# A change to a kernel

A Trainium2 kernel in raw Bass. Each change is traced through the code before it is run; then its result is given, and at the end why.

## The inputs

From the reference program:

~~~python
kernel_name = 'mk_gnn_resnorm_d2_gnn_r64_6af5fe'
~~~

The reference program's inputs, by name, type and shape:

~~~text
x: float32 [512, 128]
src: int32 [16896]
dst: int32 [16896]
edge_type_3: int32 [16896]
edge_weight: float32 [16896]
L0_gnn_conv1_wih: float32 [512, 128]
L0_gnn_conv1_whh: float32 [512, 128]
L0_gnn_conv1_bih: float32 [512]
L0_gnn_conv1_bhh: float32 [512]
L0_gnn_conv1_wl: float32 [128, 128]
L0_gnn_conv1_bl: float32 [128]
L0_gnn_conv1_wr: float32 [128, 128]
L0_gnn_conv2_wih: float32 [512, 128]
L0_gnn_conv2_whh: float32 [512, 128]
L0_gnn_conv2_bih: float32 [512]
L0_gnn_conv2_bhh: float32 [512]
L0_gnn_conv2_wl: float32 [128, 128]
L0_gnn_conv2_bl: float32 [128]
L0_gnn_conv2_wr: float32 [128, 128]
L1_gnn_weight: float32 [3, 128, 128]
~~~

## The kernel

This version passes the check below. Parts that the changes do not touch are left out, as marked.

~~~python
from contextlib import ExitStack
import numpy as np
import concourse.bass as bass
from concourse import mybir
F32 = mybir.dt.float32
F16 = mybir.dt.float16
I32 = mybir.dt.int32
ACT = mybir.ActivationFunctionType
ALU = mybir.AluOpType
P = 128
H_SCALE = 2.0 ** 8
W_SCALE = 2.0 ** 7
G_SCALE = H_SCALE * W_SCALE
EPS = 1e-5
LO = 32
WARM = 6
GATE_I, GATE_F, GATE_G, GATE_O = range(4)
BANKS = ((GATE_I, GATE_F), (GATE_G, GATE_O))
def build_program(nc, x, src, rel, turned_x, src_by_step, step_columns, src_cols, rel_cols, dst_cols, norm_cols,
                  turned_wih, turned_whh, turned_lin, bih, bhh, bl, rgcn_w, out):
    N, C = x.shape
    E = src.shape[0]
    T = E // N
    NR = rgcn_w.shape[0]
    K = N // P
    G = 4 * C
    HN = N // 2
    UN = 4
    IT = (T - 1) // UN
    SPAN = (T - 1) // 2
    DIRECT = (1, 1 + SPAN)
    DEEP = 5
    RUNS = (SPAN - 1) // DEEP
    SLOTS = DEEP * K
    fetched = [(l, t) for l in range(2) for t in range(1, T) if t not in DIRECT]
    TILES = E // P
    NPE, NG = 4, 8
    NM = NPE + NG
    GR = NM // 2
    BLOCKS = TILES // NM
    PT = BLOCKS * NPE
    GT = BLOCKS * NG
    AHEAD = 4
    NB = NR * K
    assert C == P and RUNS * DEEP == SPAN - 1 and TILES == PT + GT and N == G and NM == NB and NM <= SLOTS
    gate_table = [nc.dram_tensor(f"gate_table{l}", (N, 2 * G), F16, kind="Internal").ap() for l in range(2)]
    msg_table = nc.dram_tensor("msg_table", (N, NR * C), F32, kind="Internal").ap()
    msg_rows = msg_table.rearrange("n (r c) -> (n r) c", c=C)
    code_table = nc.dram_tensor("code_table", (PT, P), F16, kind="Internal").ap()
    with ExitStack() as ctx:
        early = ctx.enter_context(ExitStack())
        def sb_early(name, shape, dt):
            return early.enter_context(nc.sbuf_tensor(name, shape, dt))
        def sb(name, shape, dt):
            return ctx.enter_context(nc.sbuf_tensor(name, shape, dt))
        def sem(name):
            return ctx.enter_context(nc.semaphore(name))
        def pair(name):
            return [sem(f"{name}_{h}") for h in range(2)]
        gates = ctx.enter_context(nc.psum_tensor("gates", [P, 2, 2, 2 * HN], F32))
        work = ctx.enter_context(nc.psum_tensor("work", [P, 4, 512], F32))
        gate_bank = [gates[:, b // 2, b % 2, :] for b in range(4)]
        table_bank = [[gate_bank[2], gate_bank[3], work[:, 2, :], work[:, 3, :]],
                      [work[:, 0, :], work[:, 1, :], work[:, 3, :], gate_bank[2]]]
        sum_bank = [work[:, b, 0:HN] for b in (3, 2)]
        whhT = [sb_early(f"whhT{l}", [P, G], F32) for l in range(2)]
        lin_in = sb_early("lin_in", [P, 4, C], F32)
        src0_in = sb_early("src0_in", [P, N], I32)
        src_direct = sb_early("src_direct", [P, 2, N], I32)
        src_direct16 = sb_early("src_direct16", [P, 2, N], F16)
        bias_in = sb_early("bias_in", [1, 2, 2, G], F32)
        bias_sum = sb_early("bias_sum", [1, 2, G], F32)
        early.close()
        code_onehot = sb("code_onehot", [P, 2, NB, NPE * P], F16)
        msg_hi = sb("msg_hi", [P, AHEAD, GR, C], F16)
        x_nodes = sb("x_nodes", [P, K, C], F32)
        bias_parts = sb("bias_parts", [LO + 1, 2, G], F16)
        bl1_col = sb("bl1_col", [P, 1], F32)
        bl2_row = sb("bl2_row", [1, C], F32)
        rgcn_sb = sb("rgcn_sb", [P, NR, C], F32)
        src_steps = sb("src_steps", [P, T, K], I32)
        src_edges = sb("src_edges", [P, GT], I32)
        rel_edges = sb("rel_edges", [P, GT], I32)
        msg_index = sb("msg_index", [P, GT], I32)
        src_tiles = sb("src_tiles", [PT, P], I32)
        rel_tiles = sb("rel_tiles", [PT, P], I32)
        code_tiles = sb("code_tiles", [PT, P], F16)
        dst_edges = sb("dst_edges", [P, TILES], I32)
        norm_edges = sb("norm_edges", [P, TILES], F32)
        dst_f = sb("dst_f", [P, TILES], F32)
        ident = sb("ident", [P, P], F32)
        ident_scaled = sb("ident_scaled", [P, P], F16)
        ones_row = sb("ones_row", [1, P], F32)
        ones16 = sb("ones16", [LO + 1, P], F16)
        zeros16 = sb("zeros16", [P, 512], F16)
        node_iota_i = sb("node_iota_i", [P, N], I32)
        node_iota = sb("node_iota", [P, N], F16)
        block_iota_i = sb("block_iota_i", [P, NB], I32)
        block_iota = sb("block_iota", [P, NB], F32)
        xT = sb("xT", [P, N], F32)
        wihT = [sb(f"wihT{l}", [P, G], F32) for l in range(2)]
        whh_hi = [sb(f"whh_hi{l}", [P, G], F16) for l in range(2)]
        whh_lo = [sb(f"whh_lo{l}", [P, G], F16) for l in range(2)]
        linT = sb("linT", [P, 4, C], F32)
        src0_row = sb("src0_row", [P, N], F16)
        src_onehot = sb("src_onehot", [P, 3, K, N], F16)
        table_sb = sb("table_sb", [P, K, 2, G], F16)
# ... lines 108 to 115 left out
        h_full = sb("h_full", [P, 2, HN], F32)
        h_hi = sb("h_hi", [P, 2, HN], F16)
        h_lo = sb("h_lo", [P, 2, HN], F16)
        h1T = sb("h1T", [P, N], F32)
        y = sb("y", [P, K, C], F32)
        stats = sb("stats", [P, K, 6], F32)
        mean_var = sb("mean_var", [P, K, 2], F32)
        var_eps = sb("var_eps", [P, K], F32)
        std = sb("std", [P, K], F32)
        rstd = sb("rstd", [P, K], F32)
        x2 = sb("x2", [P, K, C], F32)
        x2T = sb("x2T", [P, N], F32)
        table2_sb = sb("table2_sb", [P, K, NR * C], F32)
        table2_hi = sb("table2_hi", [P, K, NR * C], F16)
        table2_lo = sb("table2_lo", [P, K, NR * C], F16)
        edge_rows = sb("edge_rows", [P, 2, NG, C], F32)
        msg_full = sb("msg_full", [P, 2, GR, C], F32)
        msg_lo = sb("msg_lo", [P, AHEAD, GR, C], F16)
# ... lines 134 to 136 left out
        result = sb("result", [P, K, C], F32)
        x_loaded = sem("x_loaded")
# ... lines 139 to 144 left out
        bl_loaded = sem("bl_loaded")
        rgcn_loaded = sem("rgcn_loaded")
        nodes_loaded = sem("nodes_loaded")
# ... lines 148 to 174 left out
        o_ready = pair("o_ready")
# ... lines 176 to 180 left out
        h_lo_ready = pair("h_lo_ready")
        sage_done = sem("sage_done")
        h1T_ready = sem("h1T_ready")
        ln = sem("ln")
        ln_std = sem("ln_std")
        x2_ready = sem("x2_ready")
        x2_turned = sem("x2_turned")
        x2T_ready = sem("x2T_ready")
        msg_projected = sem("msg_projected")
        msg_taken = sem("msg_taken")
        msg_stored = sem("msg_stored")
        table2_hi_ready = sem("table2_hi_ready")
        table2_lo_ready = sem("table2_lo_ready")
        edge_rows_in = [[sem(f"edge_rows_in{b}_{n}") for n in range(NG)] for b in range(2)]
# ... lines 195 to 202 left out
        agg_turned = sem("agg_turned")
        result_ready = sem("result_ready")
        result_stored = sem("result_stored")
        def tiles_of(c):
            by_pe, by_pool = [(True, n) for n in range(NPE)], [(False, n) for n in range(NG)]
            return by_pe + by_pool if c else by_pool + by_pe
        def edge_column(c, m):
            by_pe, n = tiles_of(c)[m]
            column = c * NPE + n if by_pe else PT + c * NG + n
            return slice(column, column + 1)
        def gathered(c, n):
            return gate_bank[2 * (c % 2) + n // 2][:, n % 2 * C:(n % 2 + 1) * C]
        def groups():
            return ((k, *divmod(k, 2)) for k in range(2 * BLOCKS))
        def steps_done(l, t):
            return l * T + t + 1
        def store_half(engine, h):
            engine.wait_ge(result_ready, 2 * (h + 1))
            engine.dma_start(out[h * HN:(h + 1) * HN, :].rearrange("(k p) c -> p k c", p=P),
                             result[:, 2 * h:2 * (h + 1), :]).then_inc(result_stored, 16)
        block = ctx.enter_context(nc.Block())
        @block.sync
        def _(sp):
            def store_chunk(l, k):
                sp.wait_ge(table_lo, l * K + k + 1)
                sp.dma_start(gate_table[l][k * P:(k + 1) * P, :],
                             table_sb[:, k, :, :].rearrange("p a g -> p (a g)")).then_inc(table_stored, 16)
            sp.dma_start(xT[:, :], turned_x).then_inc(x_loaded, 16)
            sp.dma_start(src0_in[:, :], src_by_step[0, :].partition_broadcast(P)).then_inc(src0_loaded, 16)
            sp.dma_start(bias_in[:, 0, 0, :], bih[0].rearrange("(a g) -> a g", a=1)).then_inc(bias_loaded[0], 16)
            sp.dma_start(src_steps[:, :, :], step_columns).then_inc(src_loaded, 16)
            sp.dma_start(whhT[0][:, :], turned_whh[0]).then_inc(whh_loaded[0], 16)
            sp.dma_start(lin_in[:, :, :], turned_lin).then_inc(lin_loaded, 16)
            for e, t in enumerate(DIRECT):
                sp.dma_start(src_direct[:, e, :], src_by_step[t, :].partition_broadcast(P)
                             ).then_inc(src_direct_loaded, 16)
            sp.dma_start(wihT[1][:, :], turned_wih[1]).then_inc(wih_loaded[1], 16)
            sp.dma_start(whhT[1][:, :], turned_whh[1]).then_inc(whh_loaded[1], 16)
            sp.dma_start(bias_in[:, 1, 0, :], bih[1].rearrange("(a g) -> a g", a=1)).then_inc(bias_loaded[1], 16)
            sp.dma_start(bias_in[:, 1, 1, :], bhh[1].rearrange("(a g) -> a g", a=1)).then_inc(bias_loaded[1], 16)
            sp.dma_start(bl1_col[:, :], bl[0].rearrange("(p a) -> p a", a=1)).then_inc(bl_loaded, 16)
            sp.dma_start(bl2_row[:, :], bl[1].rearrange("(a c) -> a c", a=1)).then_inc(bl_loaded, 16)
            for k in range(K):
                store_chunk(0, k)
            sp.dma_start(rgcn_sb[:, :, :], rgcn_w.rearrange("r i o -> i r o")).then_inc(rgcn_loaded, 16)
            sp.dma_start(x_nodes[:, :, :], x.rearrange("(k p) c -> p k c", p=P)).then_inc(nodes_loaded, 16)
            for buf, a in ((src_tiles, src), (rel_tiles, rel)):
                sp.dma_start(buf[:, :], a[0:PT * P].rearrange("(t p) -> t p", p=P)).then_inc(edges_loaded, 16)
            for buf, a in ((src_edges, src_cols[:, PT:]), (rel_edges, rel_cols[:, PT:]),
                           (dst_edges, dst_cols), (norm_edges, norm_cols)):
                sp.dma_start(buf[:, :], a).then_inc(edges_loaded, 16)
            sp.wait_ge(code_computed, 1)
            sp.dma_start(code_table, code_tiles[:, :]).then_inc(code_stored, 16)
            sp.wait_ge(code_stored, 16)
            for c in range(BLOCKS):
                sp.wait_ge(h_full_ready[0], T // 4 + 2 * c)
                sp.dma_start(code[:, c * NPE * P:(c + 1) * NPE * P],
                             code_table[c * NPE:(c + 1) * NPE, :].rearrange("t p -> (t p)").partition_broadcast(P)
                             ).then_inc(code_loaded, 16)
            for k in range(K):
                store_chunk(1, k)
            for k in range(K):
                sp.wait_ge(msg_taken, k + 1)
                sp.dma_start(msg_table[k * P:(k + 1) * P, :], table2_sb[:, k, :]).then_inc(msg_stored, 16)
            store_half(sp, 0)
            sp.wait_ge(result_stored, 32)
        @block.gpsimd
        def _(pool):
            pool.memset(ident[:, :], 0.0).then_inc(ident_ready, 1)
            pool.wait_ge(ident_ready, 1)
            pool.affine_select(out=ident[:, :], in_=ident[:, :], compare_op=ALU.not_equal, fill=1.0, base=0,
                               pattern=[[-1, P]], channel_multiplier=1).then_inc(ident_ready, 1)
            pool.iota(node_iota_i[:, :], pattern=[[1, N]], base=0, channel_multiplier=0).then_inc(iota_ready, 1)
            pool.iota(block_iota_i[:, :], pattern=[[P, NB]], base=0, channel_multiplier=1).then_inc(iota_ready, 1)
            pool.wait_ge(iota_ready, 2)
            pool.tensor_copy(block_iota[:, :], block_iota_i[:, :]).then_inc(iota_ready, 1)
            pool.wait_ge(src_loaded, 16)
            for turn, (l, t) in enumerate(fetched):
                j = turn % DEEP
                if turn == 0 or fetched[turn - 1][0] != l:
                    pool.wait_ge(table_stored, 16 * K * (l + 1))
                if turn >= DEEP:
                    pool.wait_ge(gates1[1], steps_done(*fetched[turn - DEEP]))
                for k in range(K):
                    pool.indirect_dma_start(
                        rows[:, j * K + k, :, :].rearrange("p a g -> p (a g)"), None, gate_table[l],
                        bass.IndirectOffsetOnAxis(src_steps[:, t, k:k + 1], axis=0)
                        ).then_inc(rows_in[j * K + k], 16)
            pool.wait_ge(edge_ready, 2)
            pool.wait_ge(msg_stored, 16 * K)
            for c in range(BLOCKS):
                if c >= 1:
                    pool.wait_ge(pe_gathered, c * NPE)
                for n in range(NG):
                    if c >= 2:
                        pool.wait_ge(msg_full_ready, (c - 2) * NM + tiles_of(c - 2).index((False, n)) + 1)
                    pool.indirect_dma_start(
                        edge_rows[:, c % 2, n, :], None, msg_rows,
                        bass.IndirectOffsetOnAxis(msg_index[:, c * NG + n:c * NG + n + 1], axis=0)
                        ).then_inc(edge_rows_in[c % 2][n], 16)
        @block.scalar
        def _(act):
# ... lines 305 to 307 left out
            def table_parts(l):
                if l == 1:
                    act.wait_ge(table_stored, 16 * K)
                for k in range(K):
                    act.wait_ge(projected, l * K + k + 1)
                    act.activation(table_sb[:, k, 0, :], table_bank[l][k], ACT.Copy).then_inc(table_hi, 1)
            table_parts(0)
            def tanh_of_cell(h, counted):
                act.wait_ge(c_ready[h], counted)
                act.activation(tanh_c[:, h, :], cell[:, h, :], ACT.Tanh).then_inc(tanh_ready[h], 1)
            def high_of_h(h, counted):
                act.wait_ge(h_full_ready[h], counted)
                act.activation(h_hi[:, h, :], h_full[:, h, :], ACT.Copy).then_inc(h_hi_ready[h], 1)
            def gates_i_f(h, counted, scale):
                act.wait_ge(gates0[h], counted)
                act.activation(act_if[:, h, :], gates[:, h, 0, :], ACT.Sigmoid, scale=scale).then_inc(if_ready[h], 1)
            def gate_g(h, counted, scale):
                act.wait_ge(gates1[h], counted)
                act.activation(act_g[:, h, :], gates[:, h, 1, 0:HN], ACT.Tanh, scale=scale).then_inc(g_ready[h], 1)
            def gate_o(h, scale):
                act.activation(act_o[:, h, :], gates[:, h, 1, HN:], ACT.Sigmoid, scale=scale).then_inc(o_ready[h], 1)
            for l in range(2):
                gates_i_f(0, l * T + 1, 1.0)
# ... lines 331 to 334 left out
                if l == 0:
                    act.wait_ge(lin_loaded, 16)
                    for a, scale in enumerate((1 / H_SCALE, 1.0) * 2):
                        act.activation(linT[:, a, :], lin_in[:, a, :], ACT.Copy, scale=scale).then_inc(lin_ready, 1)
                gates_i_f(1, l * T + 1, 1.0)
                gate_g(1, l * T + 1, 1.0)
# ... lines 341 to 354 left out
                        tanh_of_cell(1, now)
                def sage_relu(h):
                    act.wait_ge(sage_done, h + 1)
                    act.activation(h1T[:, h * HN:(h + 1) * HN], work[:, 2, h * HN:(h + 1) * HN], ACT.Relu,
                                   bias=bl1_col[:, :]).then_inc(h1T_ready, 1)
                if l == 0:
                    act.wait_ge(bl_loaded, 32)
                    sage_relu(0)
                    sage_relu(1)
                    table_parts(1)
            act.preload_act_table(ACT.Sqrt)
            def norm_std(which):
                act.wait_ge(ln, which * (2 * K + 4) + 2 * K + 3)
                act.activation(std[:, :], var_eps[:, :], ACT.Sqrt).then_inc(ln_std, 1)
            norm_std(0)
            for k in range(K):
                act.wait_ge(x2_turned, k + 1)
                act.activation(x2T[:, k * P:(k + 1) * P], work[:, k, 0:P], ACT.Copy).then_inc(x2T_ready, 1)
            for k in range(0, K, 2):
                act.wait_ge(msg_projected, k + 1)
                if k >= 2:
                    act.wait_ge(msg_taken, k)
                act.activation(table2_sb[:, k, :], gate_bank[k][:, 0:NR * C], ACT.Copy).then_inc(msg_taken, 1)
            for k in range(K):
                act.wait_ge(msg_taken, k + 1)
                act.activation(table2_hi[:, k, :], table2_sb[:, k, :], ACT.Copy).then_inc(table2_hi_ready, 1)
            for k, c, g in groups():
                if k >= 2:
                    act.wait_ge(msg_lo_ready, k - 1)
                for m in range(g * GR, (g + 1) * GR):
# ... lines 385 to 389 left out
                    act.activation(msg_full[:, k % 2, m - g * GR, :], gathered(c, n) if by_pe else edge_rows[:, c % 2, n, :],
                                   ACT.Copy, scale=norm_edges[:, edge_column(c, m)]).then_inc(msg_full_ready, 1)
                if k >= AHEAD:
                    act.wait_ge(msg_free, k - AHEAD + 1)
                act.wait_ge(msg_full_ready, (k + 1) * GR)
                act.activation(msg_hi[:, k % AHEAD, :, :], msg_full[:, k % 2, :, :], ACT.Copy).then_inc(msg_hi_ready, 1)
            act.wait_ge(msg_free, 2 * BLOCKS)
            for h in range(2):
# ... lines 398 to 402 left out
        def _(dve):
            def split_whh(l):
                dve.wait_ge(whh_loaded[l], 16)
                dve.tensor_scalar(whh_hi[l][:, :], whhT[l][:, :], W_SCALE, None,
                                  op0=ALU.mult).then_inc(whh_ready, 1)
                dve.wait_ge(whh_ready, 2 * l + 1)
                dve.scalar_tensor_tensor(whh_lo[l][:, :], whhT[l][:, :], W_SCALE, whh_hi[l][:, :],
                                         op0=ALU.mult, op1=ALU.subtract).then_inc(whh_ready, 1)
            def table_parts(l):
                for k in range(K):
                    dve.wait_ge(table_hi, l * K + k + 1)
                    dve.tensor_tensor(table_sb[:, k, 1, :], table_bank[l][k], table_sb[:, k, 0, :],
                                      ALU.subtract).then_inc(table_lo, 1)
            def split_bias(l):
                dve.wait_ge(bias_loaded[l], 32)
                dve.tensor_tensor(bias_sum[:, l, :], bias_in[:, l, 0, :], bias_in[:, l, 1, :],
                                  ALU.add).then_inc(bias_ready, 1)
                dve.wait_ge(bias_zeroed, 1)
                dve.wait_ge(bias_ready, 3 * l + 1)
                dve.tensor_copy(bias_parts[0:1, l, :], bias_sum[:, l, :]).then_inc(bias_ready, 1)
                dve.wait_ge(bias_ready, 3 * l + 2)
                dve.tensor_tensor(bias_parts[LO:LO + 1, l, :], bias_sum[:, l, :], bias_parts[0:1, l, :],
                                  ALU.subtract).then_inc(bias_ready, 1)
            dve.memset(zeros16[:, :], 0.0).then_inc(warm_ready, 1)
            dve.memset(ones16[:, :], 1.0)
            dve.memset(bias_parts[:, :, :], 0.0).then_inc(bias_zeroed, 1)
            dve.memset(ones_row[:, :], 1.0)
            split_bias(0)
            dve.wait_ge(src0_loaded, 16)
            dve.tensor_copy(src0_row[:, :], src0_in[:, :]).then_inc(src0_row_ready, 1)
            dve.wait_ge(iota_ready, 3)
            dve.wait_ge(src0_row_ready, 1)
            for b in range(K):
                dve.tensor_scalar(src_onehot[:, 0, b, :], src0_row[:, :], block_iota[:, b:b + 1], None,
                                  op0=ALU.is_equal).then_inc(src0_ready, 1)
            dve.wait_ge(ident_ready, 2)
            dve.tensor_scalar(ident_scaled[:, :], ident[:, :], G_SCALE, None, op0=ALU.mult).then_inc(ident16_ready, 1)
            table_parts(0)
            def direct_onehot(e):
                for b in range(K):
                    ins = dve.tensor_scalar(src_onehot[:, 1 + e, b, :], src_direct16[:, e, :], block_iota[:, b:b + 1],
                                            G_SCALE, op0=ALU.is_equal, op1=ALU.mult)
                ins.then_inc(direct_ready[e], 1)
# ... lines 446 to 449 left out
            def prepare_edges():
                dve.tensor_copy(node_iota[:, :], node_iota_i[:, :])
                dve.wait_ge(edges_loaded, 96)
                dve.scalar_tensor_tensor(code_tiles[:, :], rel_tiles[:, :], float(N), src_tiles[:, :],
                                         op0=ALU.mult, op1=ALU.add).then_inc(code_computed, 1)
                dve.tensor_copy(dst_f[:, :], dst_edges[:, :]).then_inc(edge_ready, 1)
                dve.scalar_tensor_tensor(msg_index[:, :], src_edges[:, :], float(NR), rel_edges[:, :],
                                         op0=ALU.mult, op1=ALU.add).then_inc(edge_ready, 1)
            def build_code(c, b):
                dve.tensor_scalar(code_onehot[:, c % 2, b, :], code[:, c * NPE * P:(c + 1) * NPE * P],
                                  block_iota[:, b:b + 1], None, op0=ALU.is_equal).then_inc(code_onehot_ready, 1)
            def new_h(h, counted):
                dve.wait_ge(tanh_ready[h], counted)
                dve.scalar_tensor_tensor(h_full[:, h, :], act_o[:, h, :], H_SCALE, tanh_c[:, h, :],
                                         op0=ALU.mult, op1=ALU.mult).then_inc(h_full_ready[h], 1)
            def low_of_h(h, counted):
                dve.wait_ge(h_hi_ready[h], counted)
                dve.tensor_tensor(h_lo[:, h, :], h_full[:, h, :], h_hi[:, h, :], ALU.subtract
                                  ).then_inc(h_lo_ready[h], 1)
            def first_cell(h):
                dve.wait_ge(g_ready[h], l * T + 1)
                dve.tensor_tensor(cell[:, h, :], act_if[:, h, 0:HN], act_g[:, h, :], ALU.mult).then_inc(c_ready[h], 1)
            def build_codes(blocks):
                if l == 1:
                    for b in blocks:
                        build_code(0, b)
            for l in range(2):
# ... lines 477 to 483 left out
                    split_whh(0)
                    split_bias(1)
                low_of_h(0, l * T + 1)
                build_codes(range(8, NB))
                first_cell(1)
                new_h(1, l * T + 1)
                if l == 0:
                    split_whh(1)
                    prepare_edges()
                    direct_onehot(1)
                def products(h):
                    dve.wait_ge(if_ready[h], now)
                    dve.tensor_tensor(prod_fc[:, h, :], act_if[:, h, HN:], cell[:, h, :], ALU.mult)
                    dve.wait_ge(g_ready[h], now)
                    dve.tensor_tensor(prod_ig[:, h, :], act_if[:, h, 0:HN], act_g[:, h, :], ALU.mult
                                      ).then_inc(ig_ready[h], 1)
                def new_cell(h):
                    dve.wait_ge(ig_ready[h], step)
                    dve.tensor_tensor(cell[:, h, :], prod_ig[:, h, :], prod_fc[:, h, :], ALU.add
                                      ).then_inc(c_ready[h], 1)
# ... lines 504 to 515 left out
                if l == 0:
                    table_parts(1)
            steps = [0]
            def link(ins):
                steps[0] += 1
                ins.then_inc(ln, 1)
            def layer_norm(which, summed, first, residual, dest, ready):
                for h in range(2):
                    chunks = (2 * h, 2 * h + 1)
                    dve.wait_ge(summed, first + h)
                    link(dve.tensor_tensor(y[:, 2 * h:2 * (h + 1), :], sum_bank[h].rearrange("p (k c) -> p k c", k=2),
                                           residual[:, 2 * h:2 * (h + 1), :], ALU.add))
                    dve.wait_ge(ln, steps[0])
                    for k in chunks:
                        link(dve.bn_stats(stats[:, k, :], y[:, k, :]))
                    for k in chunks:
                        dve.wait_ge(ln, steps[0] - 1)
                        link(dve.bn_aggr(mean_var[:, k, :], stats[:, k, :]))
                dve.wait_ge(ln, steps[0])
                link(dve.tensor_scalar(var_eps[:, :], mean_var[:, :, 1], EPS, None, op0=ALU.add))
                dve.wait_ge(ln_std, which + 1)
                link(dve.reciprocal(rstd[:, :], std[:, :]))
                dve.wait_ge(ln, steps[0])
                for k in range(K):
                    dve.tensor_scalar(dest[:, k, :], y[:, k, :], mean_var[:, k, 0:1], rstd[:, k:k + 1],
                                      op0=ALU.subtract, op1=ALU.mult).then_inc(ready, 1)
            dve.wait_ge(nodes_loaded, 16)
            layer_norm(0, sage_done, 3, x_nodes, x2, x2_ready)
            for k in range(1, K, 2):
                dve.wait_ge(msg_projected, k + 1)
                dve.wait_ge(msg_taken, k)
                dve.tensor_copy(table2_sb[:, k, :], gate_bank[k][:, 0:NR * C]).then_inc(msg_taken, 1)
            for k in range(K):
                dve.wait_ge(table2_hi_ready, k + 1)
                dve.tensor_tensor(table2_lo[:, k, :], table2_sb[:, k, :], table2_hi[:, k, :],
                                  ALU.subtract).then_inc(table2_lo_ready, 1)
            for b in range(NB):
                build_code(1, b)
            for k, c, g in groups():
                if k >= AHEAD:
                    dve.wait_ge(msg_free, k - AHEAD + 1)
                for m in range(g * GR, (g + 1) * GR):
                    dve.tensor_scalar(dst_onehot[c % 2 * NM + m], node_iota[:, :], dst_f[:, edge_column(c, m)], None,
                                      op0=ALU.is_equal).then_inc(onehot_ready, 1)
                    if c + 2 < BLOCKS:
                        if m == 0:
                            dve.wait_ge(pe_gathered, (c + 1) * NPE)
                        build_code(c + 2, m)
                dve.wait_ge(msg_hi_ready, k + 1)
                dve.tensor_tensor(msg_lo[:, k % AHEAD, :, :], msg_full[:, k % 2, :, :], msg_hi[:, k % AHEAD, :, :],
                                  ALU.subtract).then_inc(msg_lo_ready, 1)
            layer_norm(1, agg_turned, 1, x2, result, result_ready)
        @block.tensor
        def _(pe):
            def add_bias(l, k, first=False, last=False):
                return pe.matmul(table_bank[l][k], ones16[:, :], bias_parts[:, l, :], start=first, stop=last,
                                 skip_group_check=True)
            def project(l, inT, k, first=False, last=False):
                return pe.matmul(table_bank[l][k], inT[:, k * P:(k + 1) * P], wihT[l][:, :], start=first, stop=last,
                                 skip_group_check=True)
            def keep_warm(bank, n):
                for _ in range(n):
                    pe.matmul(bank, zeros16[:, 0:P], zeros16[:, :], start=True, stop=True)
            pe.wait_ge(warm_ready, 1)
            keep_warm(work[:, 0, :], WARM)
            def step0_gates(l, h, blocks):
                for k in blocks:
                    for b in range(2):
                        for q, gate in enumerate(BANKS[b]):
                            for part in range(2):
                                mm = pe.matmul(gates[:, h, b, q * HN:(q + 1) * HN],
                                               table_sb[:, k, part, gate * P:(gate + 1) * P],
                                               src_onehot[:, 0, k, h * HN:(h + 1) * HN],
                                               start=(k == 0 and q == 0 and part == 0),
                                               stop=(k == K - 1 and q == 1 and part == 1), skip_group_check=True)
                        if k == K - 1:
                            mm.then_inc((gates0, gates1)[b][h], 1)
            pe.wait_ge(x_loaded, 16)
            pe.wait_ge(wih_loaded[0], 16)
            for k in range(K):
                project(0, xT, k, first=True)
                pe.wait_ge(bias_ready, 3)
                add_bias(0, k, last=True).then_inc(projected, 1)
            pe.wait_ge(src0_ready, K)
            for k in range(K):
                pe.wait_ge(table_lo, k + 1)
                step0_gates(0, 0, (k,))
            step0_gates(0, 1, range(K))
            pe.wait_ge(ident16_ready, 1)
            pe.wait_ge(whh_ready, 2)
            pe.wait_ge(lin_ready, 4)
            pe.matmul(work[:, 2, :], linT[:, 1, :], xT[:, :], start=True, stop=False, skip_group_check=True)
            for l in range(2):
                hi, lo = whh_hi[l], whh_lo[l]
                def input_part(h, b):
                    for q, gate in enumerate(BANKS[b]):
                        for k in range(2):
                            for part in range(2):
                                mm = pe.matmul(gates[:, h, b, q * HN + k * P:q * HN + (k + 1) * P],
                                               rows[:, j * K + 2 * h + k, part, gate * P:(gate + 1) * P],
                                               ident_scaled[:, :], start=(q == 0 and k == 0 and part == 0),
                                               stop=False, skip_group_check=True)
                    return mm
                def products(h, b, weights, state, last=False):
                    for q, gate in enumerate(BANKS[b]):
                        for w in weights:
                            mm = pe.matmul(gates[:, h, b, q * HN:(q + 1) * HN], w[:, gate * P:(gate + 1) * P],
                                           state[:, h, :], start=False, stop=last and q == 1,
                                           skip_group_check=True)
                    return mm
                def recurrent(h, split):
                    pe.wait_ge(h_hi_ready[h], split)
                    products(h, 0, (hi, lo), h_hi)
                    pe.wait_ge(h_lo_ready[h], split)
                    products(h, 0, (hi,), h_lo, True).then_inc(gates0[h], 1)
                    products(h, 1, (hi, lo), h_hi)
                    products(h, 1, (hi,), h_lo, True).then_inc(gates1[h], 1)
                def direct_part(e, h, b):
                    for k in range(K):
                        for q, gate in enumerate(BANKS[b]):
                            for part in range(2):
                                pe.matmul(gates[:, h, b, q * HN:(q + 1) * HN],
                                          table_sb[:, k, part, gate * P:(gate + 1) * P],
                                          src_onehot[:, 1 + e, k, h * HN:(h + 1) * HN],
                                          start=(k == 0 and q == 0 and part == 0), stop=False, skip_group_check=True)
                for e, t in enumerate(DIRECT):
                    pe.wait_ge(direct_ready[e], 1)
                    for h in range(2):
                        pe.wait_ge(if_ready[h], l * T + t)
                        direct_part(e, h, 0)
                        pe.wait_ge(o_ready[h], l * T + t)
                        direct_part(e, h, 1)
                    for h in range(2):
                        recurrent(h, l * (T - h) + t)
                    with pe.Fori(0, RUNS) as i:
                        for j in range(DEEP):
                            before = i * DEEP + (l * T + t + j + 1)
                            for h in range(2):
# ... lines 654 to 656 left out
                                input_part(h, 0)
                                pe.wait_ge(o_ready[h], before)
                                input_part(h, 1)
                            for h in range(2):
                                recurrent(h, i * DEEP + (l * (T - h) + t + j + 1))
                def sage_node_major(h):
                    pe.wait_ge(h_full_ready[h], T * (l + 1))
                    for k in range(2):
                        mm = pe.matmul(sum_bank[h][:, k * P:(k + 1) * P], h_full[:, h, k * P:(k + 1) * P],
                                       linT[:, 2, :], start=False, stop=(k == 1), skip_group_check=True)
                    mm.then_inc(sage_done, 1)
                def sage_turned(h):
                    pe.wait_ge(h_full_ready[h], T * (l + 1))
                    pe.matmul(work[:, 2, h * HN:(h + 1) * HN], linT[:, 0, :], h_full[:, h, :], start=False, stop=True,
                              skip_group_check=True).then_inc(sage_done, 1)
                if l == 0:
                    pe.wait_ge(whh_ready, 4)
                    pe.wait_ge(bias_ready, 6)
# ... lines 675 to 678 left out
                    sage_turned(0)
                    pe.wait_ge(o_ready[1], T)
                    add_bias(1, K - 1, first=True)
                    pe.wait_ge(h1T_ready, 1)
                    project(1, h1T, 0, last=True).then_inc(projected, 1)
                    sage_turned(1)
                    project(1, h1T, 1, last=True).then_inc(projected, 1)
                    pe.wait_ge(h1T_ready, 2)
                    project(1, h1T, 2, last=True).then_inc(projected, 1)
                    project(1, h1T, 3, last=True).then_inc(projected, 1)
                    for k in range(K):
                        pe.wait_ge(table_lo, K + k + 1)
                        step0_gates(1, 0, (k,))
                    step0_gates(1, 1, range(K))
                    pe.wait_ge(bl_loaded, 32)
                    for k in range(K):
                        o = sum_bank[k // 2][:, k % 2 * P:(k % 2 + 1) * P]
                        pe.matmul(o, h1T[:, k * P:(k + 1) * P], linT[:, 3, :], start=(k % 2 == 0), stop=False,
                                  skip_group_check=True)
                        pe.matmul(o, ones_row[:, :], bl2_row[:, :], start=False, stop=False,
                                  skip_group_check=True)
                else:
                    keep_warm(work[:, 0, :], WARM)
                    sage_node_major(0)
                    keep_warm(work[:, 0, :], 2)
                    sage_node_major(1)
                    keep_warm(work[:, 0, :], 10)
            for k in range(K):
                pe.wait_ge(x2_ready, k + 1)
                pe.transpose(work[:, k, 0:P], x2[:, k, :], ident[:, :]).then_inc(x2_turned, 1)
            pe.wait_ge(rgcn_loaded, 16)
            for k in range(K):
                pe.wait_ge(x2T_ready, k + 1)
                pe.matmul(gate_bank[k][:, 0:NR * C], x2T[:, k * P:(k + 1) * P],
                          rgcn_sb[:, :, :].rearrange("p r c -> p (r c)"), start=True, stop=True).then_inc(msg_projected, 1)
            pe.matmul(work[:, 1, :], zeros16[:, 0:P], zeros16[:, :], start=True, stop=False, skip_group_check=True)
            keep_warm(work[:, 0, :], 2 * WARM)
            pe.wait_ge(table2_lo_ready, K)
            def gather(c):
                pe.wait_ge(code_onehot_ready, (c + 1) * NB)
                for n in range(NPE):
                    for b in range(NB):
                        r, k = divmod(b, K)
                        for part, table in enumerate((table2_hi, table2_lo)):
                            mm = pe.matmul(gathered(c, n), code_onehot[:, c % 2, b, n * P:(n + 1) * P],
                                           table[:, k, r * C:(r + 1) * C], start=(n % 2 == 0 and b == 0 and part == 0),
                                           stop=(n % 2 == 1 and b == NB - 1 and part == 1), skip_group_check=True)
                    mm.then_inc(pe_gathered, 1)
            def add_messages(k, slot, part):
                for m in range(GR):
                    mm = pe.matmul(work[:, 1, :], part[:, k % AHEAD, m, :], dst_onehot[slot + m], start=False, stop=False,
                                   skip_group_check=True)
                return mm
# ... lines 732 to 740 left out
            for h in range(2):
                pe.wait_ge(aggT_ready, h + 1)
                for k in range(2):
                    mm = pe.transpose(sum_bank[h][:, k * P:(k + 1) * P], aggT[:, h * HN + k * P:h * HN + (k + 1) * P],
                                      ident[:, :])
                mm.then_inc(agg_turned, 1)
_LSTM = ["wih", "whh", "bih", "bhh", "wl", "bl", "wr"]
_INS = (["x", "src", "dst", "edge_type_3", "edge_weight"]
# ... lines 749 to 762 left out
def kernel(**inputs):
# ... lines 764 to 767 left out
    for name in _INS:
        a = np.ascontiguousarray(inputs[name])
        arrays[f"in_{name}"] = a
        aps[name] = nc.dram_tensor(f"in_{name}", a.shape, mybir.dt.from_np(a.dtype), kind="ExternalInput").ap()
    out = nc.dram_tensor("out", inputs["x"].shape, F32, kind="ExternalOutput").ap()
    laid = lay_out(arrays)
    for name, a in laid.items():
        arrays[name] = a
        aps[name] = nc.dram_tensor(name, a.shape, mybir.dt.from_np(a.dtype), kind="ExternalInput").ap()
    both = {w: [aps[f"L0_gnn_conv{l}_{w}"] for l in (1, 2)] for w in ("bih", "bhh", "bl")}
# ... lines 778 to 784 left out
~~~

## The check

Each version is built for the chip and then run in the instruction-level simulator with its race detector on. The run must end, and the outputs must be finite and agree with the reference within bounds. A version can fail by a data race, a semaphore race, a deadlock, NaN or inf, wrong values, a read of memory that it has not written, or a refusal by the build. The simulator fills memory that was never written with NaN and refuses most reads of bytes that still belong to an earlier tile.

## Change 1, to the kernel above

~~~diff
--- before.py
+++ after.py
@@ -76,7 +76,8 @@
         x_nodes = sb("x_nodes", [P, K, C], F32)
         bias_parts = sb("bias_parts", [LO + 1, 2, G], F16)
         bl1_col = sb("bl1_col", [P, 1], F32)
-        bl2_row = sb("bl2_row", [1, C], F32)
+        bl2_col = sb("bl2_col", [P, 1], F32)
+        bl2_rows = sb("bl2_rows", [P, C], F32)
         rgcn_sb = sb("rgcn_sb", [P, NR, C], F32)
         src_steps = sb("src_steps", [P, T, K], I32)
         src_edges = sb("src_edges", [P, GT], I32)
@@ -90,7 +91,7 @@
         dst_f = sb("dst_f", [P, TILES], F32)
         ident = sb("ident", [P, P], F32)
         ident_scaled = sb("ident_scaled", [P, P], F16)
-        ones_row = sb("ones_row", [1, P], F32)
+        mean_of_rows = sb("mean_of_rows", [P, P], F32)
         ones16 = sb("ones16", [LO + 1, P], F16)
         zeros16 = sb("zeros16", [P, 512], F16)
         node_iota_i = sb("node_iota_i", [P, N], I32)
@@ -98,6 +99,8 @@
         block_iota_i = sb("block_iota_i", [P, NB], I32)
         block_iota = sb("block_iota", [P, NB], F32)
         xT = sb("xT", [P, N], F32)
+        xT_biased = sb("xT_biased", [P, N], F32)
+        rgcn_centred = sb("rgcn_centred", [P, NR * C], F32)
         wihT = [sb(f"wihT{l}", [P, G], F32) for l in range(2)]
         whh_hi = [sb(f"whh_hi{l}", [P, G], F16) for l in range(2)]
         whh_lo = [sb(f"whh_lo{l}", [P, G], F16) for l in range(2)]
@@ -124,7 +127,7 @@
         std = sb("std", [P, K], F32)
         rstd = sb("rstd", [P, K], F32)
         x2 = sb("x2", [P, K, C], F32)
-        x2T = sb("x2T", [P, N], F32)
+        yT = sb("yT", [P, N], F32)
         table2_sb = sb("table2_sb", [P, K, NR * C], F32)
         table2_hi = sb("table2_hi", [P, K, NR * C], F16)
         table2_lo = sb("table2_lo", [P, K, NR * C], F16)
@@ -184,8 +187,11 @@
         ln = sem("ln")
         ln_std = sem("ln_std")
         x2_ready = sem("x2_ready")
-        x2_turned = sem("x2_turned")
-        x2T_ready = sem("x2T_ready")
+        residual_ready = sem("residual_ready")
+        mean_ready = sem("mean_ready")
+        centred_ready = sem("centred_ready")
+        turned_sum_done = sem("turned_sum_done")
+        yT_ready = sem("yT_ready")
         msg_projected = sem("msg_projected")
         msg_taken = sem("msg_taken")
         msg_stored = sem("msg_stored")
@@ -241,7 +247,8 @@
             sp.dma_start(bias_in[:, 1, 0, :], bih[1].rearrange("(a g) -> a g", a=1)).then_inc(bias_loaded[1], 16)
             sp.dma_start(bias_in[:, 1, 1, :], bhh[1].rearrange("(a g) -> a g", a=1)).then_inc(bias_loaded[1], 16)
             sp.dma_start(bl1_col[:, :], bl[0].rearrange("(p a) -> p a", a=1)).then_inc(bl_loaded, 16)
-            sp.dma_start(bl2_row[:, :], bl[1].rearrange("(a c) -> a c", a=1)).then_inc(bl_loaded, 16)
+            sp.dma_start(bl2_col[:, :], bl[1].rearrange("(p a) -> p a", a=1)).then_inc(bl_loaded, 16)
+            sp.dma_start(bl2_rows[:, :], bl[1].partition_broadcast(P)).then_inc(bl_loaded, 16)
             for k in range(K):
                 store_chunk(0, k)
             sp.dma_start(rgcn_sb[:, :, :], rgcn_w.rearrange("r i o -> i r o")).then_inc(rgcn_loaded, 16)
@@ -358,7 +365,7 @@
                     act.activation(h1T[:, h * HN:(h + 1) * HN], work[:, 2, h * HN:(h + 1) * HN], ACT.Relu,
                                    bias=bl1_col[:, :]).then_inc(h1T_ready, 1)
                 if l == 0:
-                    act.wait_ge(bl_loaded, 32)
+                    act.wait_ge(bl_loaded, 48)
                     sage_relu(0)
                     sage_relu(1)
                     table_parts(1)
@@ -366,15 +373,17 @@
             def norm_std(which):
                 act.wait_ge(ln, which * (2 * K + 4) + 2 * K + 3)
                 act.activation(std[:, :], var_eps[:, :], ACT.Sqrt).then_inc(ln_std, 1)
+            for h in range(2):
+                act.wait_ge(turned_sum_done, h + 1)
+                act.activation(yT[:, h * HN:(h + 1) * HN], work[:, 1, h * HN:(h + 1) * HN], ACT.Copy).then_inc(yT_ready, 1)
             norm_std(0)
-            for k in range(K):
-                act.wait_ge(x2_turned, k + 1)
-                act.activation(x2T[:, k * P:(k + 1) * P], work[:, k, 0:P], ACT.Copy).then_inc(x2T_ready, 1)
+            act.wait_ge(ln, 2 * K + 4)
             for k in range(0, K, 2):
                 act.wait_ge(msg_projected, k + 1)
                 if k >= 2:
                     act.wait_ge(msg_taken, k)
-                act.activation(table2_sb[:, k, :], gate_bank[k][:, 0:NR * C], ACT.Copy).then_inc(msg_taken, 1)
+                act.activation(table2_sb[:, k, :], gate_bank[k][:, 0:NR * C], ACT.Copy, scale=rstd[:, k:k + 1]
+                               ).then_inc(msg_taken, 1)
             for k in range(K):
                 act.wait_ge(msg_taken, k + 1)
                 act.activation(table2_hi[:, k, :], table2_sb[:, k, :], ACT.Copy).then_inc(table2_hi_ready, 1)
@@ -426,7 +435,7 @@
             dve.memset(zeros16[:, :], 0.0).then_inc(warm_ready, 1)
             dve.memset(ones16[:, :], 1.0)
             dve.memset(bias_parts[:, :, :], 0.0).then_inc(bias_zeroed, 1)
-            dve.memset(ones_row[:, :], 1.0)
+            dve.memset(mean_of_rows[:, :], 1.0 / P)
             split_bias(0)
             dve.wait_ge(src0_loaded, 16)
             dve.tensor_copy(src0_row[:, :], src0_in[:, :]).then_inc(src0_row_ready, 1)
@@ -458,6 +467,18 @@
             def build_code(c, b):
                 dve.tensor_scalar(code_onehot[:, c % 2, b, :], code[:, c * NPE * P:(c + 1) * NPE * P],
                                   block_iota[:, b:b + 1], None, op0=ALU.is_equal).then_inc(code_onehot_ready, 1)
+            def add_bias_to_residual():
+                dve.wait_ge(bl_loaded, 48)
+                dve.wait_ge(x_loaded, 16)
+                dve.wait_ge(nodes_loaded, 16)
+                dve.tensor_scalar(xT_biased[:, :], xT[:, :], bl2_col[:, :], None, op0=ALU.add).then_inc(residual_ready, 1)
+                for k in range(K):
+                    dve.tensor_tensor(x_nodes[:, k, :], x_nodes[:, k, :], bl2_rows[:, :], ALU.add
+                                      ).then_inc(residual_ready, 1)
+            def centre_weights():
+                dve.wait_ge(mean_ready, 1)
+                dve.tensor_tensor(rgcn_centred[:, :], rgcn_sb[:, :, :].rearrange("p r c -> p (r c)"),
+                                  work[:, 0, 0:NR * C], ALU.subtract).then_inc(centred_ready, 1)
             def new_h(h, counted):
                 dve.wait_ge(tanh_ready[h], counted)
                 dve.scalar_tensor_tensor(h_full[:, h, :], act_o[:, h, :], H_SCALE, tanh_c[:, h, :],
@@ -487,6 +508,10 @@
                 build_codes(range(8, NB))
                 first_cell(1)
                 new_h(1, l * T + 1)
+                if l == 0:
+                    add_bias_to_residual()
+                else:
+                    centre_weights()
                 if l == 0:
                     split_whh(1)
                     prepare_edges()
@@ -519,7 +544,7 @@
             def link(ins):
                 steps[0] += 1
                 ins.then_inc(ln, 1)
-            def layer_norm(which, summed, first, residual, dest, ready):
+            def statistics(which, summed, first, residual):
                 for h in range(2):
                     chunks = (2 * h, 2 * h + 1)
                     dve.wait_ge(summed, first + h)
@@ -536,19 +561,22 @@
                 dve.wait_ge(ln_std, which + 1)
                 link(dve.reciprocal(rstd[:, :], std[:, :]))
                 dve.wait_ge(ln, steps[0])
+            def normalise(dest, ready):
                 for k in range(K):
                     dve.tensor_scalar(dest[:, k, :], y[:, k, :], mean_var[:, k, 0:1], rstd[:, k:k + 1],
                                       op0=ALU.subtract, op1=ALU.mult).then_inc(ready, 1)
-            dve.wait_ge(nodes_loaded, 16)
-            layer_norm(0, sage_done, 3, x_nodes, x2, x2_ready)
+            dve.wait_ge(residual_ready, K + 1)
+            statistics(0, sage_done, 3, x_nodes)
             for k in range(1, K, 2):
                 dve.wait_ge(msg_projected, k + 1)
                 dve.wait_ge(msg_taken, k)
-                dve.tensor_copy(table2_sb[:, k, :], gate_bank[k][:, 0:NR * C]).then_inc(msg_taken, 1)
+                dve.tensor_scalar(table2_sb[:, k, :], gate_bank[k][:, 0:NR * C], rstd[:, k:k + 1], None,
+                                  op0=ALU.mult).then_inc(msg_taken, 1)
             for k in range(K):
                 dve.wait_ge(table2_hi_ready, k + 1)
                 dve.tensor_tensor(table2_lo[:, k, :], table2_sb[:, k, :], table2_hi[:, k, :],
                                   ALU.subtract).then_inc(table2_lo_ready, 1)
+            normalise(x2, x2_ready)
             for b in range(NB):
                 build_code(1, b)
             for k, c, g in groups():
@@ -564,7 +592,9 @@
                 dve.wait_ge(msg_hi_ready, k + 1)
                 dve.tensor_tensor(msg_lo[:, k % AHEAD, :, :], msg_full[:, k % 2, :, :], msg_hi[:, k % AHEAD, :, :],
                                   ALU.subtract).then_inc(msg_lo_ready, 1)
-            layer_norm(1, agg_turned, 1, x2, result, result_ready)
+            dve.wait_ge(x2_ready, K)
+            statistics(1, agg_turned, 1, x2)
+            normalise(result, result_ready)
         @block.tensor
         def _(pe):
             def add_bias(l, k, first=False, last=False):
@@ -665,6 +695,8 @@
                         mm = pe.matmul(sum_bank[h][:, k * P:(k + 1) * P], h_full[:, h, k * P:(k + 1) * P],
                                        linT[:, 2, :], start=False, stop=(k == 1), skip_group_check=True)
                     mm.then_inc(sage_done, 1)
+                    pe.matmul(work[:, 1, h * HN:(h + 1) * HN], linT[:, 2, :], h_full[:, h, :], start=False, stop=(h == 1),
+                              skip_group_check=True).then_inc(turned_sum_done, 1)
                 def sage_turned(h):
                     pe.wait_ge(h_full_ready[h], T * (l + 1))
                     pe.matmul(work[:, 2, h * HN:(h + 1) * HN], linT[:, 0, :], h_full[:, h, :], start=False, stop=True,
@@ -690,27 +722,26 @@
                         pe.wait_ge(table_lo, K + k + 1)
                         step0_gates(1, 0, (k,))
                     step0_gates(1, 1, range(K))
-                    pe.wait_ge(bl_loaded, 32)
                     for k in range(K):
-                        o = sum_bank[k // 2][:, k % 2 * P:(k % 2 + 1) * P]
-                        pe.matmul(o, h1T[:, k * P:(k + 1) * P], linT[:, 3, :], start=(k % 2 == 0), stop=False,
-                                  skip_group_check=True)
-                        pe.matmul(o, ones_row[:, :], bl2_row[:, :], start=False, stop=False,
-                                  skip_group_check=True)
+                        pe.matmul(sum_bank[k // 2][:, k % 2 * P:(k % 2 + 1) * P], h1T[:, k * P:(k + 1) * P], linT[:, 3, :],
+                                  start=(k % 2 == 0), stop=False, skip_group_check=True)
+                    pe.matmul(work[:, 1, :], linT[:, 3, :], h1T[:, :], start=True, stop=False, skip_group_check=True)
+                    pe.wait_ge(residual_ready, 1)
+                    pe.matmul(work[:, 1, :], ident[:, :], xT_biased[:, :], start=False, stop=False, skip_group_check=True)
+                    pe.wait_ge(rgcn_loaded, 16)
+                    pe.matmul(work[:, 0, 0:NR * C], mean_of_rows[:, :], rgcn_sb[:, :, :].rearrange("p r c -> p (r c)"),
+                              start=True, stop=True).then_inc(mean_ready, 1)
                 else:
                     keep_warm(work[:, 0, :], WARM)
                     sage_node_major(0)
                     keep_warm(work[:, 0, :], 2)
                     sage_node_major(1)
                     keep_warm(work[:, 0, :], 10)
+            pe.wait_ge(centred_ready, 1)
             for k in range(K):
-                pe.wait_ge(x2_ready, k + 1)
-                pe.transpose(work[:, k, 0:P], x2[:, k, :], ident[:, :]).then_inc(x2_turned, 1)
-            pe.wait_ge(rgcn_loaded, 16)
-            for k in range(K):
-                pe.wait_ge(x2T_ready, k + 1)
-                pe.matmul(gate_bank[k][:, 0:NR * C], x2T[:, k * P:(k + 1) * P],
-                          rgcn_sb[:, :, :].rearrange("p r c -> p (r c)"), start=True, stop=True).then_inc(msg_projected, 1)
+                pe.wait_ge(yT_ready, k // 2 + 1)
+                pe.matmul(gate_bank[k][:, 0:NR * C], yT[:, k * P:(k + 1) * P], rgcn_centred[:, :], start=True, stop=True
+                          ).then_inc(msg_projected, 1)
             pe.matmul(work[:, 1, :], zeros16[:, 0:P], zeros16[:, :], start=True, stop=False, skip_group_check=True)
             keep_warm(work[:, 0, :], 2 * WARM)
             pe.wait_ge(table2_lo_ready, K)
~~~

### Trace

1. The diff, hunk by hunk.
 - SBUF: `bl2_row` becomes `bl2_col` [P,1] and `bl2_rows` [P,C]. `ones_row` becomes `mean_of_rows` [P,P]. `xT_biased` and `rgcn_centred` are new, and `x2T` becomes `yT`.
 - Semaphores: `x2_turned` and `x2T_ready` go. `residual_ready`, `mean_ready`, `centred_ready`, `turned_sum_done` and `yT_ready` arrive.
 - sync: three `bl_loaded` DMAs, total 48.
 - scalar: waits for 48, copies `work[:, 1]` halves to `yT`, and takes the message tables with scale `rstd`.
 - vector: memset 1/P, `add_bias_to_residual`, `centre_weights`, and the norm split into `statistics` and `normalise`.
 - tensor: turned sum in `work[:, 1, :]`, weight mean in `work[:, 0, 0:NR * C]`, no x2 transposes.

2. Sizes. `N == G` gives N = 512, so K = 4 and HN = 256. NM = 12 = NB gives NR = 3, so NR*C = 384 fp32 = 1536 bytes, within one bank. A 512-column fp32 output is exactly one 2 KiB bank. Growth is 4 + 2048 + 1536 = 3588 bytes per partition. The total cannot be formed, because `rows`, `code` and others are declared in left-out lines.

3. Do the new buffers share bytes with the early ones? Early bytes are 4096 + 2048 + 2048 + 4096 + 2048 + 8192 + 4096 = 26624. `code_onehot` (24576) and `msg_hi` (6144) fill 30720 first, so every changed buffer lies beyond the early region. Closed.

4. Is the algebra right? With x2 = (y - mean)·rstd, x2 @ W equals rstd·(y @ (W - column mean of W)). `mean_of_rows` transposed times `rgcn_sb` gives the mean over input rows on every partition. `rstd[:, k:k + 1]` belongs to node chunk k, the partitions of `gate_bank[k]`. For the turned sum, `linT[:, 3, :]` against `h1T`, the identity against `xT_biased`, and `linT[:, 2, :]` (scale 1/H_SCALE) against `h_full` give y transposed. Both residual forms carry the bias once. Values agree.

5. Counts. One `statistics` call links, per half, 1 + 2 + 2 = 5, so 10, then `var_eps` 11 and reciprocal 12. `norm_std(0)` waits for 11, and the new `act.wait_ge(ln, 2 * K + 4)` waits for 12, which is the written `rstd`. The second norm's `var_eps` is 23, matching 12 + 11. `residual_ready` reaches 1 with `xT_biased` and 5 with the last `x_nodes` chunk; the waits are 1 and K + 1 = 5.

6. Could the early vector wait for `nodes_loaded` deadlock? Sync issues that load after `store_chunk(0, k)`, which needs `table_lo` 1 to 4, all produced by `table_parts(0)` earlier in the vector stream. The three `bl_loaded` DMAs are earlier still. In layer 1, `centre_weights` waits for `mean_ready`; PE needs `residual_ready` 1 and `rgcn_loaded`, both available by then. No cycle.

7. Is `work[:, 0]` free for the mean? It was `table_bank[1][0]`; its readers finished before `table_lo` 5, and PE has waited through 8. `centre_weights` reads it before the vector loop's instructions feeding the layer-1 recurrence, and PE's later `keep_warm(work[:, 0, :], WARM)` follows waits on those. `rgcn_sb` reaches the vector engine through PE's load wait and `mean_ready`. The subtraction has one PSUM input, which is legal.

8. Is `work[:, 1]` free for the sum? It was `table_bank[1][1]`, freed at `table_lo` 6. `start=True` over 512 columns sets the bits, and all later adds use `start=False`. The zero matmul that reopens the bank follows `yT_ready` 2. Gate-bank overwrites wait for `yT_ready`, after the scalar queue's last gate reads.

9. Do the two halves of `work[:, 1]` keep engines apart? With h = 0, PE does `pe.matmul(work[:, 1, h * HN:(h + 1) * HN], ...).then_inc(turned_sum_done, 1)` on columns 0 to 255. Scalar passes `act.wait_ge(turned_sum_done, h + 1)` at 1 and reads columns 0 to 255. PE goes on to `keep_warm(work[:, 0, :], 2)` and `sage_node_major(1)`, whose only wait is `pe.wait_ge(h_full_ready[h], T * (l + 1))`. It then writes columns 256 to 511 of the same bank.

10. Does anything order that scalar read against the second write? `h_full_ready[1]` comes from the vector `new_h(1)`, which depends on scalar's last tanh, an instruction before the `yT` copy. PE's first `yT_ready` wait comes after both halves and the ten warm matmuls. `turned_sum_done` orders only first write before read. Nothing makes PE wait for the first copy.

11. Are disjoint columns enough? The Trainium skill's PSUM page says a TensorE write and a ScalarE read on one bank and quadrant collide even at disjoint columns, and advises guarding by bank. Both accesses here cover all four quadrants. By contrast, `sage_turned(0)` and `sage_turned(1)` in bank 2 have `pe.wait_ge(h1T_ready, 1)` between them, and `sum_bank` puts its halves in banks 3 and 2. This pair has no such line.

12. Remaining places. `statistics(1, ...)` waits for `x2_ready` K before overwriting `y`, and `normalise` follows the `rstd` link. `mean_of_rows` is set before the bias work whose semaphore PE awaits. Mid-group reading of half 0 is permitted when synchronised. None of these fails.

13. Weighing: arithmetic, counts and progress hold. The one fault found is the unordered scalar read of bank 1 against PE's second-half write, with no closing edge in the printed lines. Actual overlap depends on how far apart the two halves finish, which leaves some room for passing. The forecast is a PSUM bank conflict, a data race.

Verdict before the run: it fails with a data race (chance of passing: 27 in 100).

### Result

The version failed with a data race.

~~~text
PsumBankConflict: PSUM bank conflict (core 0): PE WRITE(work) and the earlier Activation READ(work) both use PSUM bank 5, partitions 0-31, and nothing orders them: the earlier instruction is Activation instruction #675 and engine PE is only synchronized with Activation instructions through #674.
Prior Instruction I-1512 : ACT Activation wait:S[turned_sum_done]>=1 out=[dt.float32@yT_set:[[512, 128], [1, 256]]] in=[dt.float32@work_set+512:[[2048, 128], [1, 256]], 0, 1, 0] func=ActivationFunctionType.Copy  update:S[yT_ready]++1
Current Instruction I-4643 :  PE Matmult out=[dt.float32@work_set+768:[[2048, 128], [1, 256]]] in=[dt.float32@h_full_set+256:[[512, 128], [1, 256]], dt.float32@linT_set+256:[[512, 128], [1, 128]]] start_tensor_calc=False stop_tensor_calc=True tile_size=(128, 128) tile_position=(0, 0)  update:S[turned_sum_done]++1
~~~

## Trying a fix

Steps 9 to 11 found this fault. PSUM bank 5 is `work[:, 1, :]`. The reader I-1512, Activation #675, copies half 0 after `turned_sum_done` 1. I-4643 writes half 1 while PE is synchronized only through #674. PE must first wait for `yT_ready` 1.

~~~diff
--- before.py
+++ after.py
@@ -696,4 +696,6 @@
                                        linT[:, 2, :], start=False, stop=(k == 1), skip_group_check=True)
                     mm.then_inc(sage_done, 1)
+                    if h == 1:
+                        pe.wait_ge(yT_ready, 1)
                     pe.matmul(work[:, 1, h * HN:(h + 1) * HN], linT[:, 2, :], h_full[:, h, :], start=False, stop=(h == 1),
                               skip_group_check=True).then_inc(turned_sum_done, 1)
~~~

The wait puts the second turned write after the first `yT` copy. That copy needs only `turned_sum_done` 1 and earlier scalar work, so no cycle arises. `sage_done` is raised before the wait, and the second `yT_ready` increment is ordered after it. The other printed bank handovers have waits. The remaining risk is a fault hidden behind the first, in left-out lines or in the values; it weighs little against the closed edge. Chance of passing: 88 in 100.

The patched version passed the check.

The run confirms that the one added wait closes the reported pair and that the rest passes in the simulator; the patched version was not run on a chip. The patch cures the fault. It gives up the overlap of the first `yT` copy with PE's second turned matmul, which the shared bank forbids anyway. Another place to mend is the scalar side: wait for `turned_sum_done` 2 before the first copy, which gives up draining half 0 early.

## Why change 1 failed

The rule comes from the message and from the Trainium skill's PSUM page: two engines on one bank and quadrant need an order, even at disjoint columns.

The original kernel had no turned sum in `work[:, 1, :]`, and its x2 transposes used a separate bank per k.

A chip would be harmed if the accesses overlap: the skill page reports error status 1004 and mostly wrong read data. Whether they overlap in time here was not run.

The trace in hindsight. The forecast was right. Steps 9 to 11 decided it: they name the pair, the missing edge and the bank rule. Step 13 is false in "Actual overlap depends on how far apart the two halves finish, which leaves some room for passing": the message reports that "nothing orders them", so distance in time gives no room in this check. The recounts hold: 26624 early bytes, 30720 covering bytes, 3588 bytes of growth, `ln` at 11, 12 and 23, and `residual_ready` at 5. The message's "through #674" fits step 10's path through the last tanh, though it does not name that instruction. Steps 6 to 8 rest at their edges on left-out lines. The patched version leaves what they describe as it was and passes, which agrees with them.

To carry over. When an accumulation is split into halves so that another engine can drain the first early, check that the halves lie in different PSUM banks or in different 32-partition quadrants, or that the second half's write waits for the first half's read.
